# A change to a kernel

A Trainium2 kernel in Tile. Each change is traced through the code before it is run; then its result is given, and at the end why.

## The reference

~~~python
import numpy as np
import jax
import jax.numpy as jnp
def _softmax(x, axis=-1):
    return jax.nn.softmax(x, axis=axis)
def _gelu(x):
    return jax.nn.gelu(x, approximate=True)
def _silu(x):
    return jax.nn.silu(x)
def _sigmoid(x):
    return jax.nn.sigmoid(x)
def _layernorm(x, axis=-1, eps=1e-05):
    m = jnp.mean(x, axis=axis, keepdims=True)
    v = jnp.var(x, axis=axis, keepdims=True)
    return (x - m) / jnp.sqrt(v + eps)
def _scatter_add(tgt, idx, src, axis=0):
    return tgt.at[idx].add(src)
def _segment_sum(src, seg, n):
    return jax.ops.segment_sum(src, seg, n)
kernel_name = 'mk_gnn_preln_d1_gnn_r8_bad59f'
def setup_inputs(seed: int=0):
    np.random.seed(seed)
    _w = jnp.asarray
    def _rec_inputs():
        import jax
        import jax.numpy as jnp
        _gk = jax.random.key(seed)
        x = -0.0003713 + 1 * jax.random.normal(jax.random.fold_in(_gk, 1), (12500, 256), jnp.float32)
        src = jax.random.randint(jax.random.fold_in(_gk, 2), (200000,), 0, 12500, jnp.int32)
        dst = jnp.minimum((12500 * jax.random.uniform(jax.random.fold_in(_gk, 3), (200000,)) ** 2.0).astype(jnp.int32), 99999)
        _o = jnp.argsort(dst, stable=True)
        src = src[_o]
        dst = dst[_o]
        return (x, src, dst)
    x, src, dst = _rec_inputs()
    def _L0_gnn_setup():
        import jax, jax.numpy as jnp
        import numpy as np
        N, HID, HEADS = (6250, 256, 8)
        D = HID // HEADS
        E = 100000
        def _gnn_layer(x, edge_index, Wq, bq, Wk, bk, Wv, bv, Wskip, bskip, gamma, beta):
            n = x.shape[0]
            src, dst = (edge_index[0], edge_index[1])
            q = (x @ Wq + bq).reshape(n, HEADS, D)
            k = (x @ Wk + bk).reshape(n, HEADS, D)
            v = (x @ Wv + bv).reshape(n, HEADS, D)
            logits = jnp.einsum('ehd,ehd->eh', q[dst], k[src]) / jnp.sqrt(jnp.float32(D))
            seg_max = jax.ops.segment_max(logits, dst, num_segments=n)
            expv = jnp.exp(logits - seg_max[dst])
            denom = jax.ops.segment_sum(expv, dst, num_segments=n)
            attn = expv / denom[dst]
            agg = jax.ops.segment_sum(attn[:, :, None] * v[src], dst, num_segments=n)
            out = agg.reshape(n, HID) + (x @ Wskip + bskip)
            h = jax.nn.gelu(out, approximate=False)
            y = x + h
            mu = jnp.mean(y, axis=-1, keepdims=True)
            var = jnp.var(y, axis=-1, keepdims=True)
            return (y - mu) / jnp.sqrt(var + 1e-05) * gamma + beta
        key = jax.random.key(seed)
        ks = jax.random.split(key, 12)
        s = 0.02
        x = jax.random.normal(ks[0], (N, HID), dtype=jnp.float32)
        edge_index = jax.random.randint(ks[1], (2, E), 0, N, dtype=jnp.int64)
        Wq = jax.random.normal(ks[2], (HID, HID), dtype=jnp.float32) * s
        bq = jnp.zeros((HID,), dtype=jnp.float32)
        Wk = jax.random.normal(ks[3], (HID, HID), dtype=jnp.float32) * s
        bk = jnp.zeros((HID,), dtype=jnp.float32)
        Wv = jax.random.normal(ks[4], (HID, HID), dtype=jnp.float32) * s
        bv = jnp.zeros((HID,), dtype=jnp.float32)
        Wskip = jax.random.normal(ks[5], (HID, HID), dtype=jnp.float32) * s
        bskip = jnp.zeros((HID,), dtype=jnp.float32)
        gamma = jnp.ones((HID,), dtype=jnp.float32)
        beta = jnp.zeros((HID,), dtype=jnp.float32)
        return {'x': x, 'edge_index': edge_index, 'Wq': Wq, 'bq': bq, 'Wk': Wk, 'bk': bk, 'Wv': Wv, 'bv': bv, 'Wskip': Wskip, 'bskip': bskip, 'gamma': gamma, 'beta': beta}
    _L0_gnn_all = _L0_gnn_setup()
    _L0_gnn_in = {k: v for k, v in _L0_gnn_all.items() if k in ('Wq', 'bq', 'Wk', 'bk', 'Wv', 'bv', 'Wskip', 'bskip', 'gamma', 'beta')}
    del _L0_gnn_all
    return {'x': x, 'src': src, 'dst': dst, 'L0_gnn_Wq': _L0_gnn_in['Wq'], 'L0_gnn_bq': _L0_gnn_in['bq'], 'L0_gnn_Wk': _L0_gnn_in['Wk'], 'L0_gnn_bk': _L0_gnn_in['bk'], 'L0_gnn_Wv': _L0_gnn_in['Wv'], 'L0_gnn_bv': _L0_gnn_in['bv'], 'L0_gnn_Wskip': _L0_gnn_in['Wskip'], 'L0_gnn_bskip': _L0_gnn_in['bskip'], 'L0_gnn_gamma': _L0_gnn_in['gamma'], 'L0_gnn_beta': _L0_gnn_in['beta']}
def reference(x, src, dst, L0_gnn_Wq, L0_gnn_bq, L0_gnn_Wk, L0_gnn_bk, L0_gnn_Wv, L0_gnn_bv, L0_gnn_Wskip, L0_gnn_bskip, L0_gnn_gamma, L0_gnn_beta):
    import jax
    import jax.numpy as jnp
    def _L0_gnn_ref(x, edge_index, Wq, bq, Wk, bk, Wv, bv, Wskip, bskip, gamma, beta):
        import jax, jax.numpy as jnp
        import numpy as np
        N, HID, HEADS = (6250, 256, 8)
        D = HID // HEADS
        E = 100000
        def _gnn_layer(x, edge_index, Wq, bq, Wk, bk, Wv, bv, Wskip, bskip, gamma, beta):
            n = x.shape[0]
            src, dst = (edge_index[0], edge_index[1])
            q = (x @ Wq + bq).reshape(n, HEADS, D)
            k = (x @ Wk + bk).reshape(n, HEADS, D)
            v = (x @ Wv + bv).reshape(n, HEADS, D)
            logits = jnp.einsum('ehd,ehd->eh', q[dst], k[src]) / jnp.sqrt(jnp.float32(D))
            seg_max = jax.ops.segment_max(logits, dst, num_segments=n)
            expv = jnp.exp(logits - seg_max[dst])
            denom = jax.ops.segment_sum(expv, dst, num_segments=n)
            attn = expv / denom[dst]
            agg = jax.ops.segment_sum(attn[:, :, None] * v[src], dst, num_segments=n)
            out = agg.reshape(n, HID) + (x @ Wskip + bskip)
            h = jax.nn.gelu(out, approximate=False)
            y = x + h
            mu = jnp.mean(y, axis=-1, keepdims=True)
            var = jnp.var(y, axis=-1, keepdims=True)
            return (y - mu) / jnp.sqrt(var + 1e-05) * gamma + beta
        return _gnn_layer(x, edge_index, Wq, bq, Wk, bk, Wv, bv, Wskip, bskip, gamma, beta)
    edge_index = jnp.stack([src, dst])
    h = jnp.maximum(_layernorm(x, axis=-1), 0.0)
    x = x + _L0_gnn_ref(h, edge_index, L0_gnn_Wq, L0_gnn_bq, L0_gnn_Wk, L0_gnn_bk, L0_gnn_Wv, L0_gnn_bv, L0_gnn_Wskip, L0_gnn_bskip, L0_gnn_gamma, L0_gnn_beta)
    return x
~~~

## The kernel

This version passes the check below. Parts that the changes do not touch are left out, as marked.

~~~python
import math
from contextlib import ExitStack
import concourse.bass as bass
import concourse.tile as tile
from concourse import mybir
from concourse._compat import with_exitstack
from concourse.bass import ds
from concourse.masks import make_identity
F32 = mybir.dt.float32
F32R = mybir.dt.float32r
BF16 = mybir.dt.bfloat16
I32 = mybir.dt.int32
U8 = mybir.dt.uint8
AF = mybir.ActivationFunctionType
# ... lines 15 to 20 stand in the diff
P = 128
HEADS = 8
BIG = 1.0e38
OFF = 1 << 20
EPS = 1e-5
S = 8
K = 3
CH = K * P
WN = 64
# ... lines 30 to 34 left out
SURE = 50
PAD = 127.0
ROOM = 128
QT = 6
IN_RANGE = "every node's number in the tables made on the chip is clamped to the list of nodes"
@with_exitstack
def gnn_kernel(ctx: ExitStack, tc: tile.TileContext, x, src, dst, Wq, bq, Wk, bk, Wv, bv,
               Wskip, bskip, gamma, beta, out):
    nc = tc.nc
    N, HID = x.shape
    E = src.shape[0]
    D = HID // HEADS
    KC = HID // P
    SUMS = HEADS * (D + 1)
    KV = 2 * HID
    NBLK = N // P + 1
    NP = NBLK * P
    NB = next(n for n in (7, 6, 5, 4, 3, 2, 1) if NBLK % n == 0)
    assert HID % P == 0 and NP + P <= OFF and NBLK <= P and N > P
    dram = ctx.enter_context(tc.tile_pool(name="dram", bufs=1, space=DRAM))
    consts = ctx.enter_context(tc.tile_pool(name="consts", bufs=1))
# ... lines 56 to 60 left out
    w_s = consts.tile([P, KC, HID], F32, name="w_s")
# ... lines 62 to 70 left out
    def rows(t, a):
        return nc.scalar.dma_start(t, bass.AP(tensor=a.tensor, offset=a.offset,
                                              ap=[[0, t.shape[0]], [1, HID]]))
    def pieces(b3, b, scale):
        with tc.tile_pool(name="pcs", bufs=1) as pool:
            left = pool.tile([3, 3, HID], F32, name="left")
            t = pool.tile([3, 3, HID], BF16, name="piece")
            own = pool.tile([3, 2], F32, name="piece_of")
# ... lines 79 to 96 left out
    def transposed(pool, psum, h):
# ... lines 98 to 100 left out
        hT = pool.tile([P, KC, P], F32, name="hT")
# ... lines 102 to 112 left out
    def project():
        last, turned, products = None, None, []
# ... lines 115 to 121 left out
        with tc.tile_pool(name="proj_c", bufs=1) as cpool, \
                tc.tile_pool(name="proj", bufs=2) as pool, \
                tc.tile_pool(name="proj_ps", bufs=2, space=PSUM) as psum:
# ... lines 125 to 150 left out
            def prepare(g):
# ... lines 152 to 170 left out
                last = nc.vector.scalar_tensor_tensor(nr[:, :, 0], mv[:, :, 0], -1.0, nr[:, :, 1],
# ... lines 172 to 180 left out
            for g, (b0, n) in enumerate(zip(starts, sizes)):
# ... lines 182 to 199 left out
                for b in range(n):
                    hT, turned = transposed(pool, psum, h[:, b, :])
# ... lines 202 to 235 left out
    def finish(pool, psum, n, xt, sums, weights, h, b_s, bet, o):
# ... lines 237 to 242 left out
        for b in range(n):
            hT, _ = transposed(pool, psum, h[:, b, :])
# ... lines 245 to 262 left out
    NST = -(-(LEN + LEN // 128) // (CH - 1))
# ... lines 264 to 267 left out
    NT = NP + P
    NSLOT = (NBLK + S - 1) // 2 * 2
    assert NSLOT <= P
    pl = ctx.enter_context(tc.tile_pool(name="plan", bufs=1))
# ... lines 272 to 274 left out
    slot_row = pl.tile([1, NSLOT // 2, 4], I32, name="slot_row")
# ... lines 276 to 279 left out
    with tc.tile_pool(name="pln", bufs=1) as pool, tc.tile_pool(name="pln_e", bufs=1) as ep, \
            tc.tile_pool(name="pln_ps", bufs=1, space=PSUM) as psum:
# ... lines 282 to 290 left out
    with branch.Else():
# ... lines 292 to 295 left out
        with tc.tile_pool(name="gfin", bufs=2) as pool, \
                tc.tile_pool(name="gfin_c", bufs=1) as cpool, \
                tc.tile_pool(name="gfin_ps", bufs=2, space=PSUM) as psum:
# ... lines 299 to 302 left out
            for b0 in range(0, NBLK, NB):
                xt = pool.tile([P, NB, HID], F32, name="x_f")
                sums = pool.tile([P, NB, SUMS], F32, name="sums")
# ... lines 306 to 329 left out
def load_edges(nc, pool, a, E, C, fill, name):
    t = pool.tile([P, C], I32, name=name)
    full, rest = divmod(E, C)
# ... lines 333 to 346 left out
def make_plan(tc, pool, ep, psum, src, dst, N, LEN, NST, SLACK, NT, dram, ident, flag, idx, d0_row,
              slot_row, e_tab, pen_tab, products, bytes_x, bytes_row):
    nc = tc.nc
    E = src.shape[0]
    STEP = CH - 1
    C = -(-max(E, (S - 1) * LEN + SLACK + STEP * NST + 1) // P)
# ... lines 353 to 379 left out
    last = pool.tile([NST, S], F32, name="last")
# ... lines 381 to 391 left out
    step = pool.tile([NST, 1], F32, name="step")
    nc.gpsimd.iota(step, pattern=[[0, 1]], base=0, channel_multiplier=STEP,
                   allow_small_or_imprecise_dtypes=True)
# ... lines 395 to 427 left out
    turn = pool.tile([NST, S], F32, name="turn")
# ... lines 429 to 467 left out
    nc.vector.tensor_scalar(full, done, float(P), None, op0=OP.is_ge)
# ... lines 469 to 522 left out
    M = slot_row.shape[1] * 2
# ... lines 524 to 528 left out
    due = pool.tile([1, M], I32, name="due")
    nc.gpsimd.iota(due, pattern=[[1, M // 2], [0, 2]], base=0, channel_multiplier=0)
    nc.vector.tensor_scalar(due, due, FIN_RATE, None, op0=OP.mult)
    nc.vector.tensor_scalar(due, due, 5, None, op0=OP.arith_shift_right)
    late = pool.tile([1, 2, M], F32, name="late")
# ... lines 534 to 599 left out
def make_near(tc, near, near_n, late):
    nc = tc.nc
    with tc.tile_pool(name="near", bufs=1) as pool:
# ... lines 603 to 618 left out
        for out, count, first, w, twice, base in parts:
# ... lines 620 to 645 left out
            if base:
                ends = pool.tile([6 * S, 1], F32, name="near_e")
                nc.vector.tensor_sub(ends, pick[:, 3:4], pick[:, 5:6])
                nc.vector.tensor_scalar(out[:, ::w], grp[:, ::w], ends, None, op0=OP.mult)
def walk_streams(tc, N, HID, NST, KL, many, ident, idx, d0_row, slot_row, near, near_n, e_tab, pen_tab, h_tab,
                 kv_tab, q_pc, table, x, out, w_s, one_row, b_s3, b_o3, gam, eps):
    nc = tc.nc
    KV = kv_tab.shape[1]
    SUMS = HID + HEADS
    D = HID // HEADS
    SH = S * HEADS
    KC = HID // P
    NT = table.shape[1]
    NPAIR = slot_row.shape[1]
    tab = table.rearrange("s n d -> (s n) d")
    latest = {}
    def keep(ins):
        before = latest.get(ins.ins.engine)
        if before is not None:
            tc.add_manual_dep(ins.ins, before, mybir.DependencyInfo(
# ... lines 666 to 674 stand in the diff
        return a.rearrange("n d -> (n d)").bitcast(U8), 4 * d
    def at_byte(a, first, n, used):
        flat, size = a
        first = nc.s_assert_within(first, 0, flat.shape[0] - n * size,
                                   skip_runtime_bounds_check_because=IN_RANGE)
        return flat[ds(first, n * size)].rearrange("(n d) -> n d", d=size)[:, :4 * used]
    x_b, out_b, h_b, q_b, tab_b = (bytes_of(a) for a in (x, out, h_tab, q_pc, tab))
    row_b = [bytes_of(table[s]) for s in range(S)]
    BX, BR = 4 * HID, 4 * KV
    class Pair:
        own, depth = "", 2
        def __init__(self, pool, m, ps_h, ps_o, keep):
            self.pool, self.m, self.ps_h, self.ps_o, self.keep = pool, m, ps_h, ps_o, keep
        def places(self):
            self.sums = self.pool.tile([P, 2, SUMS], F32, name="sums")
# ... lines 690 to 692 left out
            self.g = self.sums.rearrange("p b d -> p (b d)")[:, :2 * HID].rearrange(
                "p (b d) -> p b d", b=2)
            self.y = self.o
        def fetch(self):
            self.places()
            rows = loaded(slot_row[0:1, self.m, 0:4], (S * NT - P) * BR)
            for b in range(2):
                self.rows_of(self.sums[:, b, :], tab_b, rows[2 + b], SUMS)
                self.rows_of(self.x[:, b, :], x_b, rows[b], HID)
                self.rows_of(self.h[:, b, :], h_b, rows[b], HID)
        def rows_of(self, t, tab, first, used):
            self.keep(nc.sync.dma_start(t.bitcast(U8), at_byte(tab, first, P, used)))
        def divisors(self):
            self.den = self.pool.tile([P, 2, HEADS], F32, name="den")
            self.keep(nc.vector.tensor_scalar(self.den, self.sums[:, :, :HEADS], 1e-30, None,
                                              op0=OP.max))
            self.keep(nc.vector.reciprocal(self.den, self.den))
        def turn(self):
            ps = self.ps_h()
            for b in range(2):
# ... lines 713 to 720 stand in the diff
                self.sums[:, :, HEADS:].rearrange("p b (h d) -> p b h d", h=HEADS),
                self.den[:, :, :, None].to_broadcast([P, 2, HEADS, D])))
        def skip(self):
            self.ps = self.ps_o()
            self.keep(nc.tensor.matmul(self.ps, one_row, b_s3, start=True, stop=False,
                                       skip_group_check=True))
            for b in range(2):
                for c in range(KC):
                    self.keep(nc.tensor.matmul(self.ps[:, b, :], self.hT[:, b, c, :], w_s[:, c, :],
                                               start=False, stop=False, skip_group_check=True))
        def add(self):
            for b in range(2):
                self.keep(nc.tensor.matmul(self.ps[:, b, :], ident, self.o[:, b, :], start=False,
                                           stop=True, skip_group_check=True))
        def gelu(self):
            self.keep(nc.scalar.activation(self.g, self.ps, AF.Gelu))
        def stats(self):
            self.keep(nc.vector.tensor_add(self.g, self.g, self.h))
            st = self.pool.tile([P, 2, 6], F32, name="st")
            self.mv = self.pool.tile([P, 2, 2], F32, name="mv" + self.own, bufs=self.depth)
            for b in range(2):
                self.keep(nc.vector.bn_stats(st[:, b, :], self.g[:, b, :]))
            for b in range(2):
                self.keep(nc.vector.bn_aggr(self.mv[:, b, :], st[:, b, :]))
        def root(self):
            self.rstd = self.pool.tile([P, 2], F32, name="rstd" + self.own, bufs=self.depth)
            self.keep(nc.scalar.activation(self.rstd, self.mv[:, :, 1], AF.Sqrt, bias=eps))
        def factors(self):
            self.nm = self.pool.tile([P, 2], F32, name="nm" + self.own, bufs=self.depth)
            self.keep(nc.vector.reciprocal(self.rstd, self.rstd))
            self.keep(nc.vector.scalar_tensor_tensor(self.nm, self.mv[:, :, 0], -1.0, self.rstd,
                                                     op0=OP.mult, op1=OP.mult))
        def normal(self):
            for b in range(2):
                self.keep(nc.scalar.activation(self.g[:, b, :], self.g[:, b, :], AF.Identity,
                                               scale=self.rstd[:, b:b + 1],
                                               bias=self.nm[:, b:b + 1]))
        def shifted(self):
            self.xb = hot_ps.tile([P, 2, HID], F32, name="ps_hot")
            self.keep(nc.tensor.matmul(self.xb, one_row, b_o3, start=True, stop=False,
                                       skip_group_check=True))
            for b in range(2):
                self.keep(nc.tensor.matmul(self.xb[:, b, :], ident, self.x[:, b, :], start=False,
                                           stop=True, skip_group_check=True))
        def scale(self):
            self.keep(nc.vector.tensor_mul(self.g, self.g,
                                           gam[:, None, :].to_broadcast([P, 2, HID])))
            self.keep(nc.vector.tensor_add(self.y, self.g, self.xb))
        def store(self, b):
            if b == 0 and not self.own:
# ... lines 771 to 781 stand in the diff
            self.x = room[:, 2 * SUMS:2 * SUMS + 2 * HID].rearrange("p (b d) -> p b d", b=2)
            self.h = room[:, 2 * SUMS + 2 * HID:2 * SUMS + 4 * HID].rearrange(
                "p (b d) -> p b d", b=2)
            self.o = self.g = self.sums[:, :, HEADS:]
            self.y = self.x
        def fetch_rows(self):
            self.places()
            rows = loaded(slot_row[0:1, self.m, 0:4], (S * NT - P) * BR)
            self.nodes, self.rows = rows[:2], rows[2:]
            for b, node in enumerate(self.nodes):
                self.rows_of(self.x[:, b, :], x_b, node, HID)
                self.rows_of(self.h[:, b, :], h_b, node, HID)
        def fetch_sums(self):
            for b, row in enumerate(self.rows):
                self.rows_of(self.sums[:, b, :], tab_b, row, SUMS)
    rest = []
    with ExitStack() as es:
        def pool_of(name, bufs, **kw):
            return es.enter_context(tc.tile_pool(name=name, bufs=bufs, **kw))
        one = pool_of("wk1", 1)
        gath = pool_of("gath", 1)
        early = pool_of("early", 3)
        hold = pool_of("hold", 2)
        hot = pool_of("hot", 2)
        work = pool_of("work", 2)
        fin = pool_of("fin", 2)
        qe_ps = pool_of("qe_ps", 2, space=PSUM)
        hot_ps = pool_of("hot_ps", 2, space=PSUM)
# ... lines 810 to 816 left out
        for i in range(2):
            t = one.tile([P, S, HEADS], F32, name=f"wden{i}")
            nc.vector.memset(t, 1.0)
            wden.append(t)
        def nodes(c):
            return loaded(d0_row[0:1, c * S:(c + 1) * S], (N - 1) * BR)
        dummy = one.tile([1, 2], F32, name="dummy")
        nc.vector.memset(dummy, 1.0)
        def table_of(function):
            keep(nc.scalar.activation(dummy[:, 1:2], dummy[:, 0:1], function))
        def tiles_of(c):
            return KL if c == NST - 1 else K
        rows = [[gath.tile([P, S, KV], F32, name=f"kv{i}{j}") for j in range(K)] for i in range(2)]
        ORDER = (1, 0, 2)
        turned = xt_ps.tile([P, CH + 2 * SH], F32, name="ps_x")
        step = [dict() for _ in range(NST + 3)]
# ... lines 833 to 863 left out
        def gather_next(c, j, part):
            if 0 <= c < NST - 2 and j < tiles_of(c + 2):
                gather(c + 2, j, range(2 * part, 2 * part + 2), latest[DVE] if part else None)
        def hot_e(c, i):
            if i == 0:
                step[c]["to_e"] = hot.tile([P, QT, CH], F32R, name="to_e")
            ps = hot_ps.tile([P, S * WN], F32, name="ps_hot")
# ... lines 871 to 874 left out
        def hot_n(c, j):
            n = near_n.shape[1]
            if j == 0:
                step[c]["to_n"] = hot.tile([P, K, n], F32, name="to_n", bufs=1)
            ps = hot_ps.tile([P, S * WN], F32, name="ps_hot")[:, :n]
            keep(nc.tensor.matmul(ps, step[c]["et"][:, j * P:(j + 1) * P], near_n, start=True,
                                  stop=True))
            keep(nc.scalar.activation(step[c]["to_n"][:, j, :], ps, AF.Relu, scale=-1.0,
                                      bias=ones))
        def spread(c, j, half):
            g = step[c]
            ps = qe_ps.tile([P, 2, 2, HID], F32, name="ps_qe")
            for a in range(2):
                for b in range(2):
                    i, at, w = rows_of(4 * half + 2 * a + b)
                    keep(nc.tensor.matmul(ps[:, b, a, :],
                                          g["to_e"][at:at + w, i, j * P:(j + 1) * P],
                                          g["qw"][at:at + w, i, :], start=True, stop=True))
            g["qe", half] = ps
        def times(c, j, half):
            g = step[c]
            k = g["kv"][j][:, 4 * half:4 * half + 4, :HID].rearrange("p (a b) d -> p a b d", a=2)
            keep(nc.vector.tensor_tensor(k, g["qe", half].rearrange("p b a d -> p a b d"), k,
                                         op=OP.mult))
        def total(c, j):
            g = step[c]
            if j == 0:
                g["L"] = work.tile([P, K, SH], F32, name="L")
            keep(nc.vector.tensor_reduce(g["L"][:, j, :].rearrange("p (s h) -> p s h", s=S),
                                         g["kv"][j][:, :, :HID].rearrange(
                                             "p s (h d) -> p s h d", h=HEADS),
                                         AX.X, OP.add))
        def turn(c, j):
            g = step[c]
            keep(nc.tensor.transpose(turned[:SH, j * P:(j + 1) * P], g["L"][:, j, :], ident))
            if j == 0:
                keep(nc.scalar.copy(turned[:SH, 0:1],
                                    low0 if c == 0 else step[c - 1]["M"][:, CH - 1:]))
        def maxima(c):
            g = step[c]
            n = tiles_of(c) * P
            X, R, pen = turned[:SH, :n], turned[SH:, :n], g["pen"]
            M = g["M"] = work.tile([SH, CH], F32, name="M")[:, :n]
            W = g["W"] = work.tile([SH, CH], F32, name="W", bufs=1)[:, :n]
            keep(nc.vector.tensor_tensor_scan(R, pen[:SH, :n], X, -BIG, op0=OP.add, op1=OP.max))
            keep(nc.vector.tensor_tensor_scan(mirrored(M, 0, n), mirrored(pen[SH:, :], 1, n),
                                              mirrored(R, 0, n), -BIG, op0=OP.add, op1=OP.max))
            keep(nc.vector.tensor_tensor(W, X, M, op=OP.subtract))
        def exponent(c):
            W = step[c]["W"]
            keep(nc.scalar.activation(W, W, AF.Exp))
# ... lines 926 to 928 left out
        def turn_back(c):
            for j in range(tiles_of(c)):
                keep(nc.tensor.transpose(weight(j).rearrange("p s h -> p (s h)"),
                                         step[c]["W"][:, j * P:(j + 1) * P], ident[:SH, :SH]))
        def carried(c):
            g = step[c]
            g["vw"] = [work.tile([P, S, SUMS], F32, name="vw", bufs=K) for _ in range(K)]
            keep(nc.scalar.copy(wden[c % 2][0:1], g["kv"][0][0:1, :, HID - HEADS:HID]))
        def weigh(c, j):
            g = step[c]
            t = g["vw"][j]
            wj = weight(j)
            keep(nc.vector.tensor_tensor(
                t[:, :, HEADS:].rearrange("p s (h d) -> p s h d", h=HEADS),
                wj[:, :, :, None].to_broadcast([P, S, HEADS, D]),
                g["kv"][j][:, :, HID:].rearrange("p s (h d) -> p s h d", h=HEADS), op=OP.mult))
            if j == 0:
# ... lines 946 to 959 stand in the diff
            ps = g["ps", i]
            for j in tiles:
                for s in streams:
# ... lines 963 to 976 stand in the diff
                for s in streams:
                    at = where(s)[1]
                    keep(nc.scalar.copy(step[c + 1]["kv"][0][0:1, s, HID - HEADS:],
                                        ps[at:at + 1, :]))
            for s in streams:
                _, at, w = where(s)
                keep(nc.sync.dma_start(at_byte(row_b[s], g["nodes"][s], USED[w], SUMS),
                                       g["sums"][at + 1:at + 1 + USED[w], i, :].bitcast(U8)))
        due = {}
        for m in range(NPAIR):
            due.setdefault(min(NST, FIN_FIRST + m * FIN_RATE // 32), []).append(m)
        assert all(len(ms) == 1 for c, ms in due.items() if c < NST)
        rest = due.get(NST - 1, []) + due.get(NST, [])
        extra = [m for m in rest if m >= SURE]
        rest = [m for m in rest if m < SURE]
# ... lines 992 to 996 left out
        for c in range(2):
            for j in range(tiles_of(c)):
# ... lines 999 to 1004 left out
        for half in range(2):
            spread(0, 0, half)
        for i in range(QT):
            hot_e(1, i)
        for j in range(K - 1):
            for half in range(2):
                times(0, j, half)
                spread(0, j + 1, half)
            total(0, j)
# ... lines 1014 to 1040 stand in the diff
                                 lambda: hot_ps.tile([P, 2, KC, P], F32, name="ps_hot"),
                                 lambda: ag_ps.tile([P, 2 * HID], F32, name="ps_a").rearrange(
                                     "p (b d) -> p b d", b=2),
                                 keep)
            if c + 2 < NST:
                windows(c + 2)
            for half in range(2):
                times(c, K - 1, half)
                gather_next(c - 1, 1, 1 + half)
                spread(c + 1, 0, half)
            if older:
                older.shifted()
            total(c, K - 1)
            gather_next(c - 1, 1, 3)
            if c:
                weigh(c - 1, K - 1)
                gather_next(c - 1, K - 1, 0)
            turn(c, K - 1)
            if older:
                older.scale()
                older.store(0)
                older.store(1)
            if pair:
                pair.fetch()
            maxima(c)
            gather_next(c - 1, K - 1, 1)
            if before:
                before.stats()
            if c:
                add_up(c - 1, 0, range(K - 1, K))
                add_up_products(c - 1, 1)
            exponent(c)
            turn_back(c)
            if c:
                add_up_results(c - 1, 1)
            if c:
                add_up(c - 1, 2)
            carried(c)
            for half in range(2):
                times(c + 1, 0, half)
                gather_next(c - 1, K - 1, 2 + half)
                spread(c + 1, 1, half)
            total(c + 1, 0)
            weigh(c, 1)
            gather_next(c, 0, 0)
            for j in range(K):
                hot_n(c, j)
            turn(c + 1, 0)
            if before:
                before.root()
            if pair:
                pair.turn()
                pair.divisors()
                pair.divide()
                pair.skip()
# ... lines 1096 to 1098 left out
            if pair:
                table_of(AF.Gelu)
                pair.add()
                pair.gelu()
            if pair or before:
                table_of(AF.Exp)
            for half in range(2):
                times(c + 1, 1, half)
                gather_next(c, 0, 1 + half)
                if tiles_of(c + 1) == K:
                    spread(c + 1, K - 1, half)
            total(c + 1, 1)
            gather_next(c, 0, 3)
            if before:
                before.factors()
            weigh(c, 0)
            gather_next(c, 1, 0)
# ... lines 1116 to 1131 stand in the diff
            add_up(c, 0, range(K - 1))
            if c + 2 < NST:
# ... lines 1134 to 1222 stand in the diff
            if i > 1:
                lasts[i - 2].scale()
                lasts[i - 2].store(0)
                lasts[i - 2].store(1)
        if extra:
            with tc.If(many > 0):
                for m in extra:
                    p = Pair(fin, m, lambda: hot_ps.tile([P, 2, KC, P], F32, name="ps_hot"),
                             lambda: ag_ps.tile([P, 2 * HID], F32, name="ps_a").rearrange(
                                 "p (b d) -> p b d", b=2), lambda ins: ins)
                    for stage in (p.fetch, p.turn, p.skip, p.divisors, p.divide, p.add, p.gelu,
                                  p.stats, p.root, p.factors, p.normal, p.shifted, p.scale):
                        stage()
                    for b in range(2):
                        p.store(b)
def walk_partitions(tc, src, dst, N, NP, HID, ident, flag, q_tab, kv_tab, table, dram):
    nc = tc.nc
    E = src.shape[0]
    KV = kv_tab.shape[1]
    D = HID // HEADS
    SUMS = HID + HEADS
    ROW = SUMS + HEADS
    T = 8
    C = -(-E // (P * T)) * T
# ... lines 1247 to 1252 left out
    edge = walk.enter_context(tc.tile_pool(name="edge", bufs=1))
    dst_i = load_edges(nc, edge, dst, E, C, N, "dst_g")
    src_i = load_edges(nc, edge, src, E, C, 0, "src_g")
    with tc.tile_pool(name="zero", bufs=1) as pool:
# ... lines 1257 to 1272 left out
    with tc.tile_pool(name="prep", bufs=1) as pool:
# ... lines 1274 to 1279 left out
        own = pool.tile([P, 1], F32, name="own")
        nc.gpsimd.iota(own, pattern=[[0, 1]], base=NP, channel_multiplier=1,
                       allow_small_or_imprecise_dtypes=True)
# ... lines 1283 to 1285 left out
        nc.vector.scalar_tensor_tensor(d, first, own, d, op0=OP.mult, op1=OP.add)
# ... lines 1287 to 1293 left out
    gath = walk.enter_context(tc.tile_pool(name="gath", bufs=3))
    acc = walk.enter_context(tc.tile_pool(name="acc", bufs=4))
    small = walk.enter_context(tc.tile_pool(name="small", bufs=3))
    loaded = {}
# ... lines 1298 to 1306 left out
        loaded[c] = (qt, kvt)
# ... lines 1308 to 1311 left out
    for c in range(NCHUNK):
# ... lines 1313 to 1324 left out
        nc.scalar.activation(
            pen[:, :SC].rearrange("p (h t) -> p h t", h=HEADS)[:, :, 1:],
            same[:, None, c * T:(c + 1) * T].to_broadcast([P, HEADS, T]), AF.Copy,
            scale=BIG, bias=-BIG)
        R = small.tile([P, HEADS, T + 1], F32, name="R")
        M = small.tile([P, HEADS, T + 1], F32, name="M")
# ... lines 1331 to 1364 left out
    with tc.tile_pool(name="mrg", bufs=1) as pool, \
            tc.tile_pool(name="mrg_ps", bufs=1, space=PSUM) as psum:
# ... lines 1367 to 1405 left out
        step = pool.tile([P, P], F32, name="step")
        nc.gpsimd.iota(step, pattern=[[-1, P]], base=0, channel_multiplier=1,
                       allow_small_or_imprecise_dtypes=True)
# ... lines 1409 to 1411 left out
        before = pool.tile([P, 2, P], F32, name="before")
# ... lines 1413 to 1432 left out
def sort_edges(tc, src_i, dst_i, sorted_d, ident, nblk):
    nc = tc.nc
    C = dst_i.shape[1]
    with tc.tile_pool(name="srt", bufs=1) as one, tc.tile_pool(name="srt2", bufs=2) as two, \
            tc.tile_pool(name="srt_ps", bufs=1, space=PSUM) as psum:
# ... lines 1438 to 1440 left out
        step = one.tile([P, P], F32, name="s_step")
        nc.gpsimd.iota(step, pattern=[[1, P]], base=0, channel_multiplier=-1,
                       allow_small_or_imprecise_dtypes=True)
        above = one.tile([P, P], F32, name="above")
        below = one.tile([P, P], F32, name="below")
        nc.vector.tensor_scalar(above, step, 0.0, None, op0=OP.is_gt)
        nc.vector.tensor_scalar(below, step, 0.0, None, op0=OP.is_lt)
# ... lines 1448 to 1484 left out
        with tc.For_i(0, C, 1) as i:
# ... lines 1486 to 1505 left out
            pair = two.tile([P, 2], I32, name="pair")
# ... lines 1507 to 1517 left out
def kernel(**inputs):
# ... lines 1519 to 1525 left out
    for name in _INS:
        a = _np.ascontiguousarray(inputs[name])
        arrays[f"in_{name}_dram"] = a
        args.append(nc.dram_tensor(f"in_{name}_dram", a.shape, _mybir.dt.from_np(a.dtype),
                                   kind="ExternalInput").ap())
    args.append(nc.dram_tensor("out_0_dram", inputs['x'].shape, _mybir.dt.float32,
# ... lines 1532 to 1536 left out
~~~

## The check

Each version is built for the chip and then run in the instruction-level simulator with its race detector on. The run must end, and the outputs must be finite and agree with the reference within bounds. A version can fail by a data race, a semaphore race, a deadlock, NaN or inf, wrong values, a read of memory that it has not written, or a refusal by the build. The simulator fills memory that was never written with NaN and refuses most reads of bytes that still belong to an earlier tile. Tile gives a tile its slot at its first write; tiles of one tag take their slots in the order in which the code first writes them, while other ready work may be reordered; a deadlock over slots is found when the kernel is built.

## Change 1, to the kernel above

~~~diff
--- before.py
+++ after.py
@@ -15,6 +15,7 @@
 OP = mybir.AluOpType
 AX = mybir.AxisListType
 SP = mybir.EngineType.SP
+POOL = mybir.EngineType.Pool
 DVE = mybir.EngineType.DVE
 PSUM = bass.MemoryType.PSUM
 DRAM = bass.MemoryType.DRAM
@@ -666,9 +667,9 @@
                 mybir.DependencyClass.NoSync, mybir.DependencyReason.DATA), reason="kept order")
         latest[ins.ins.engine] = ins.ins.name
         return ins
-    def loaded(a, most):
+    def loaded(a, most, engine=SP):
         return nc.values_load_multi_w_load_instructions(
-            a, engines=[SP], min_val=0, max_val=most,
+            a, engines=[engine], min_val=0, max_val=most,
             skip_runtime_bounds_check_because=IN_RANGE)[1]
     def bytes_of(a):
         n, d = a.shape
@@ -713,8 +714,10 @@
                 for c in range(KC):
                     self.keep(nc.tensor.transpose(ps[:, b, c, :], self.h[:, b, c * P:(c + 1) * P],
                                                   ident))
-            self.hT = self.pool.tile([P, 2, KC, P], F32, name="hT", bufs=1)
+            self.hT = self.turned_h()
             self.keep(nc.scalar.copy(self.hT, ps))
+        def turned_h(self):
+            return self.pool.tile([P, 2, KC, P], F32, name="hT", bufs=1)
         def divide(self):
             self.keep(nc.vector.tensor_mul(
                 self.o.rearrange("p b (h d) -> p b h d", h=HEADS),
@@ -771,11 +774,20 @@
                 self.nodes = loaded(slot_row[0:1, self.m, 0:2], (N - P) * BX)
             self.keep(nc.sync.dma_start(at_byte(out_b, self.nodes[b], P, HID),
                                         self.y[:, b, :].bitcast(U8)))
+        def store_aside(self):
+            nodes = loaded(slot_row[0:1, self.m, 0:2], (N - P) * BX, POOL)
+            for b in range(2):
+                self.keep(nc.gpsimd.dma_start(at_byte(out_b, nodes[b], P, HID),
+                                              self.y[:, b, :].bitcast(U8)))
     class Last(Pair):
-        own, depth = "_l", 4
-        def __init__(self, pool, m, room, ps_h, ps_o, keep):
+        own, depth = "_l", 5
+        def __init__(self, pool, m, room, early, ps_h, ps_o, keep):
             Pair.__init__(self, pool, m, ps_h, ps_o, keep)
-            self.room = room
+            self.room, self.early = room, early
+        def turned_h(self):
+            if not self.early:
+                return Pair.turned_h(self)
+            return self.room[:, :2 * KC * P].rearrange("p (b k d) -> p b k d", b=2, k=KC)
         def places(self):
             room = self.room
             self.sums = room[:, :2 * SUMS].rearrange("p (b d) -> p b d", b=2)
@@ -946,14 +958,16 @@
                 keep(nc.vector.tensor_tensor(t[:, :, :HEADS], wj, wden[c % 2], op=OP.mult))
             else:
                 keep(nc.vector.tensor_copy(t[:, :, :HEADS], wj))
+        def turns(c):
+            return range(K) if c < NST - 2 else (1, 0, 2)[:tiles_of(c)]
         def add_up(c, i, tiles=range(K)):
             add_up_products(c, i, tiles)
-            if tiles[-1] == tiles_of(c) - 1:
+            if tiles[-1] == turns(c)[-1]:
                 add_up_results(c, i)
         def add_up_products(c, i, tiles=range(K)):
             g = step[c]
             streams = [s for s in range(S) if where(s)[0] == i]
-            if tiles[0] == 0:
+            if tiles[0] == turns(c)[0]:
                 g["ps", i] = (hot_ps.tile([P, 2 * HID], F32, name="ps_hot")
                               if i == 1 or i == 2 and c > NST - 3 else
                               ag_ps.tile([P, 2 * HID], F32, name="ps_a"))[:, :SUMS]
@@ -963,14 +977,16 @@
                     _, at, w = where(s)
                     keep(nc.tensor.matmul(ps[at:at + w, :],
                                           g["to_n"][:, j, i * P + at:i * P + at + w],
-                                          g["vw"][j][:, s, :], start=j == 0,
-                                          stop=j == tiles_of(c) - 1, skip_group_check=True))
+                                          g["vw"][j][:, s, :], start=j == turns(c)[0],
+                                          stop=j == turns(c)[-1], skip_group_check=True))
         def add_up_results(c, i):
             g = step[c]
             streams = [s for s in range(S) if where(s)[0] == i]
             ps = g["ps", i]
             if i == 0:
-                g["sums"] = work.tile([P, 3, SUMS], F32, name="sums_w", bufs=1)
+                g["sums"] = (work.tile([P, 3, SUMS], F32, name="sums_w", bufs=1) if c < NST - 1
+                             else half_of(step[c - 1]["kv"][0], 1)[:, :3 * SUMS].rearrange(
+                                 "p (i d) -> p i d", i=3))
                 g["nodes"] = nodes(c)
             keep(nc.scalar.copy(g["sums"][:, i, :], ps))
             if c + 1 < NST:
@@ -1014,27 +1030,11 @@
             if j == 0:
                 nc.vector.memset(step[0]["kv"][0][0:1, :, HID - HEADS:], 0.0)
             turn(0, j)
-        assert len(rest) <= 4
-        lasts, banks = [], {}
-        def room(i):
-            if i % 2 == 0:
-                room.tile = rows[NST % 2][i // 2].rearrange("p s d -> p (s d)")
+        def half_of(t, i):
             half = S * KV // 2
-            return room.tile[:, i % 2 * half:i % 2 * half + half]
-        def bank(i):
-            def get():
-                if i % 2 == 0:
-                    banks[i // 2] = qe_ps.tile([P, 2, 2, HID], F32, name="ps_qe")
-                return banks[i // 2][:, i % 2]
-            return get
-        def last(i):
-            if i < len(rest):
-                lasts.append(Last(fin, rest[i], room(i),
-                                  lambda: hot_ps.tile([P, 2, KC, P], F32, name="ps_hot"),
-                                  bank(i), keep))
-                lasts[i].fetch_rows()
+            return t.rearrange("p s d -> p (s d)")[:, i * half:i * half + half]
         pair = before = older = None
-        for c in range(NST - 1):
+        for c in range(NST - 2):
             pair_next = None
             if c in due:
                 pair_next = Pair(fin, due[c][0],
@@ -1116,16 +1116,6 @@
             turn(c + 1, 1)
             if before:
                 before.normal()
-            if c == NST - 2:
-                if before:
-                    before.shifted()
-                    before.scale()
-                    before.store(0)
-                    before.store(1)
-                if pair_next:
-                    pair_next.fetch()
-                for i in range(4):
-                    last(i)
             if c + 2 < NST:
                 for i in range(QT // 2, QT):
                     hot_e(c + 2, i)
@@ -1134,89 +1124,142 @@
                 penalties(c + 2)
             if c + 3 < NST:
                 prefetch(c + 3)
-            if c == NST - 2:
-                weigh(c, K - 1)
-                add_up(c, 0, range(K - 1, K))
-                add_up(c, 1)
-                if pair_next:
-                    pair_next.turn()
-                    pair_next.skip()
-            if c == NST - 2:
-                add_up(c, 2)
-            older, before, pair = before if c < NST - 2 else None, pair, pair_next
+            older, before, pair = before, pair, pair_next
             if c > 1:
                 step[c - 2] = None
-        c = NST - 1
-        for j in range(tiles_of(c)):
-            if tiles_of(c) == K and j < 2:
-                times(c, K - 1, j)
-            hot_n(c, j)
-            if tiles_of(c) == K and j == 1:
-                total(c, K - 1)
-        if tiles_of(c) == K:
-            turn(c, K - 1)
-        maxima(c)
-        exponent(c)
-        if before:
-            before.stats()
-        if pair:
-            pair.divisors()
-            pair.divide()
-        turn_back(c)
-        carried(c)
-        if before:
-            before.root()
-        weigh(c, 0)
-        if before:
-            before.factors()
-        if pair:
-            table_of(AF.Gelu)
-            pair.add()
-            pair.gelu()
-        if before:
-            before.normal()
-            before.shifted()
-        for p in lasts[:1]:
-            p.turn()
-        for j in range(1, tiles_of(c) - 1):
-            weigh(c, j)
+        a, b = NST - 2, NST - 1
+        assert tiles_of(b) == 2 and a in due and len(rest) == 4 and older and before and pair
+        banks = []
+        def bank():
+            if not banks:
+                t = qe_ps.tile([P, 2, 2, HID], F32, name="ps_qe")
+                banks.extend((t[:, 1], t[:, 0]))
+            return banks.pop()
+        def last(m, t, i, early):
+            return Last(fin, m, half_of(t, i), early,
+                        lambda: hot_ps.tile([P, 2, KC, P], F32, name="ps_hot"), bank, keep)
+        kv = step[a]["kv"]
+        spare = rows[b % 2][K - 1]
+        late = last(due[a][0], spare, 0, False)
+        lasts = [last(rest[0], spare, 1, True), last(rest[1], kv[1], 0, False),
+                 last(rest[2], kv[1], 1, False), last(rest[3], kv[0], 0, False)]
+        pair.ps_o = bank
+        older.shifted()
+        for half in range(2):
+            times(a, K - 1, half)
+            gather_next(a - 1, 1, 1 + half)
+            spread(b, 0, half)
+        total(a, K - 1)
+        gather_next(a - 1, 1, 3)
+        weigh(a - 1, K - 1)
+        turn(a, K - 1)
+        older.scale()
+        older.store(0)
+        older.store(1)
+        pair.fetch()
+        maxima(a)
+        add_up(a - 1, 0, range(K - 1, K))
+        add_up_products(a - 1, 1)
+        exponent(a)
+        turn_back(a)
+        add_up_results(a - 1, 1)
+        add_up(a - 1, 2)
+        late.fetch_rows()
+        lasts[0].fetch_rows()
+        carried(a)
+        for half in range(2):
+            times(b, 0, half)
+            spread(b, 1, half)
+        total(b, 0)
+        weigh(a, 1)
+        for j in range(K):
+            hot_n(a, j)
+        turn(b, 0)
+        add_up_products(a, 0, (1,))
+        pair.turn()
+        late.fetch_sums()
+        lasts[1].fetch_rows()
+        lasts[2].fetch_rows()
+        for half in range(2):
+            times(b, 1, half)
+        total(b, 1)
+        pair.skip()
+        turn(b, 1)
+        weigh(a, 0)
+        lasts[3].fetch_rows()
+        late.turn()
+        late.skip()
+        weigh(a, 2)
+        maxima(b)
+        add_up_products(a, 0, (0,))
+        add_up_products(a, 1, (1, 0))
+        exponent(b)
+        before.stats()
+        add_up(a, 0, (2,))
+        add_up_products(a, 2, (1, 0))
+        turn_back(b)
+        add_up(a, 1, (2,))
+        add_up(a, 2, (2,))
+        carried(b)
+        for j in range(2):
+            hot_n(b, j)
+        lasts[0].turn()
+        lasts[0].skip()
+        weigh(b, 1)
+        pair.divisors()
+        pair.divide()
+        pair.add()
         for i in range(3):
-            add_up(c, i, range(tiles_of(c) - 1))
-        weigh(c, tiles_of(c) - 1)
+            add_up_products(b, i, (1,))
+        table_of(AF.Gelu)
+        pair.gelu()
+        weigh(b, 0)
         for i in range(3):
-            add_up(c, i, range(tiles_of(c) - 1, tiles_of(c)))
-        for p in lasts[:1]:
-            p.skip()
-        if before:
-            before.scale()
+            add_up(b, i, (0,))
         for p in lasts:
             p.fetch_sums()
-        if pair:
-            pair.stats()
-            pair.root()
-            pair.factors()
-            pair.normal()
-            pair.shifted()
-            pair.scale()
-            table_of(AF.Gelu)
-        for p in lasts[1:]:
-            p.turn()
-            p.skip()
-        for p in (before, pair):
-            if p:
-                p.store(0)
-                p.store(1)
-        for p in lasts:
-            p.divisors()
-            p.divide()
-            p.add()
+        late.divisors()
+        late.divide()
+        late.add()
+        late.gelu()
+        pair.stats()
+        lasts[1].turn()
+        lasts[1].skip()
+        late.stats()
+        table_of(AF.Sqrt)
+        ends = (before, pair, late)
+        for p in ends:
+            p.root()
+        for p in ends:
+            p.factors()
+        for p in ends:
+            p.normal()
+        lasts[2].turn()
+        lasts[2].skip()
+        for i, p in enumerate(ends):
+            p.shifted()
+            p.scale()
+            p.store_aside()
+            if i == 0:
+                lasts[3].turn()
+                lasts[3].skip()
+            elif i == 1:
+                lasts[0].divisors()
+                lasts[0].divide()
+                lasts[0].add()
+        table_of(AF.Gelu)
+        for i, p in enumerate(lasts):
+            if i:
+                p.divisors()
+                p.divide()
+                p.add()
             p.gelu()
         table_of(AF.Sqrt)
-        for i in range(len(lasts) + 2):
-            if i < len(lasts):
+        for i in range(6):
+            if i < 4:
                 lasts[i].stats()
                 lasts[i].root()
-            if 0 < i <= len(lasts):
+            if 0 < i <= 4:
                 lasts[i - 1].factors()
                 lasts[i - 1].normal()
                 lasts[i - 1].shifted()
~~~

### Trace

1. Hunks in order.
- `POOL` is added, and `loaded` takes an engine.
- `turn` gets `hT` through `turned_h`. Tag `hT` keeps `bufs=1`.
- `store_aside` stores through the GpSimd queue. `Last` has depth 5 and a flag `early`, which puts `hT` in `room[:, :512]`.
- `turns(c)` sets the accumulation order to (1,0,2) for the last two steps. It moves tile allocation, `start` and `stop`.
- `sums` of the last step moves into half 1 of `step[a]["kv"][0]`.
- `room`, `bank` and `last` are replaced by `half_of`, and the loop ends at `NST - 2`.
- The `c == NST - 2` blocks are removed.
- A new tail covers steps a and b. It touches `ps_qe` (2 slots), `ps_hot` (2), `ps_a`, `vw` (3), `to_n` (1), `hT` (1), `turned` and the kv tiles.

2. Room sizes. A kv tile has 8·512 = 4096 floats, so a half has 2048. `places` uses 528 + 512 + 512 = 1552. The new `sums` takes 792. The early `hT` takes floats 0..511, which overlap `sums` at 0..527. `lasts[0].turn()` and `skip()` both precede `fetch_sums`, which waits on the skip matmuls within one tile. `x` and `h` start at 528 and are untouched.

3. Are rooms overwritten before their last read?
- `kv[1]` of step a is fetched into after `weigh(a, 1)`. Its `times` and `total` ran in the last loop trip.
- `lasts[3].fetch_rows()` writes floats 528..1551 of `kv[0]`, after `weigh(a, 0)` and `carried(a)`.
- The b `sums` go to floats 2048..2839 of the same tile, disjoint from that room.
- `spare = rows[b % 2][2]` held step a-1's tile 2, last read by `weigh(a - 1, K - 1)`. `gather_next(a-1, 2, ·)` is a no-op because `2 < tiles_of(b)` is false, so dropping those calls loses nothing.
- `gather_next(a, ·)` fails `c < NST - 2`.
- Whether `step[c]["kv"]` is `rows[c % 2]` lies in lines left out.

4. Accumulation flags. For a, `turns` = (1,0,2). Group 0 runs `(1,)` with start, `(0,)`, then `add_up(a, 0, (2,))` with stop and results. Groups 1 and 2 run `(1, 0)` then `(2,)`. For b, `turns` = (1,0): `(1,)` starts and `(0,)` ends. Each group has its own tile, so no foreign `start` lands in an open bank.

5. Does `weigh(b, 0)` see the carry? `add_up_results(a, i)` writes `step[b]["kv"][0][0:1, s, HID - HEADS:]` for all three i before `carried(b)`. `total(b, 0)` has already read the k part, and `turn(b, 0)` overwrites column 0 of `turned` from `step[a]["M"]`, which `maxima(a)` wrote. The order matches the loop's.

6. `turned`. `maxima(b)` writes columns 0..255. By the shape `CH + 2 * SH`, the extra columns have room for two of the three tiles' weights, but `weight(j)` is left out. All three `weigh(a, ·)` precede `turn_back(b)`. `weigh(a, 2)` follows `turn(b, 1)`; the removed code also placed it after `turn(c + 1, 1)`, and both accesses are tracked on one tile.

7. `ps_qe`, two slots, tiles in first-write order.
- Q1 and Q2 come from `spread(b, 0, ·)`, each after a `times(a, 2, half)` frees a slot.
- Q3 and Q4 come from `spread(b, 1, ·)` and are read by `times(b, 1, ·)`.
- B1 comes from `pair.skip()` (half 0) after those reads. `late.skip()` takes half 1.
- B2 serves `lasts[0]` and `lasts[1]`.
- B3 is first written by `lasts[2].skip()` and needs B1 released. B1's readers `pair.gelu()` and `late.gelu()` stand earlier.
- `lasts[3]` takes B3's second half.

Each half is 512 floats, one bank. The Trainium skill, "PSUM — Partial Sum Buffer", states that `first_mm` clears only the bank containing the output, so the sibling group survives.

8. `ps_hot`, two slots. In the stretch around step a, the order is `older.xb`, (a-1,1), (a-1,2) if a-1 > NST-3 (false, so `ps_a`), three `hot_n(a)`, `pair.turn`, `late.turn`, (a,1), (a,2). Both (a,·) groups are released by their results before `hot_n(b, ·)`. Then come `lasts[0].turn`, (b,1), (b,2), released by `add_up(b, i, (0,))`, then `lasts[1].turn` and `lasts[2].turn`. Each `shifted` is followed at once by `scale`. At most two are live and no cycle forms.

9. `ps_a`. With `pair.ps_o = bank`, (a,0) is the only tile held from `add_up_products(a, 0, (1,))` to its results. `before.ps` was read by `gelu` in the loop. (b,0) follows the results of (a,0). Depth is left out, but demand is one at a time.

10. `hT`, one slot. `pair.turn/skip`, `late.turn/skip` and `lasts[1..3]` each skip before the next turn. `pair.skip` needs Q3's slot, freed by `times(b, 1, 0)`, which stands earlier.

11. `vw`, three slots. `weigh(b, 1)` follows every `add_up` of a. `carried(b)` declares three tiles but writes two; `vw[2]` of b was also unwritten before the change whenever `tiles_of(b)` was 2, which the new assert requires. `to_n` of b is written after a's last products. `W` of b follows `turn_back(a)`.

12. `fin`, two slots per tag. `pair.fetch()` follows `older.store`, so `before` and `pair` are the two live. `mv`, `rstd` and `nm` without a suffix have depth 2 for `before` and `pair`. The `_l` tags have depth 5 for `late` plus four lasts. `den` and `st` are consumed before the third allocation.

13. Table reads. `late.fetch_sums()` stands after the results of a-1. In the old code, `pair_next = due[a]` fetched in trip a after the same results and before a's own, so the same rows are needed. `pair.fetch()` keeps its loop place. The lasts fetch after b's results. The byte views derive from `table`; how Tile orders register-offset accesses is not printed.

14. `store_aside`. It issues a U8-to-U8 DMA from GpSimd with offsets loaded on `POOL`, the issuing engine. The source is SBUF: `y` is `o` or `x`, written by `scale`. Writes to `out` now come from two queues. The Trainium skill, "DMA: Bandwidth & Descriptors", states that nothing orders DMAs except completion semaphores, so order depends on Tile's tracking of `out`. `Last.store` uses `self.nodes` from `fetch_rows` on SP, now loaded earlier; five sets of four registers are live against four before.

15. The assert `tiles_of(b) == 2 and a in due and len(rest) == 4` depends on `KL`, `FIN_RATE` and `FIN_FIRST`, all left out. The passing code bounded `len(rest) <= 4`.

16. Weighing. No printed line gives a certain fault. The possible ones are the new assert or register pressure at build, a slot cycle hidden in the omitted lines, and a race on `out` between queues. The riskiest new access is B3 waiting on B1, closed by `late.gelu()` standing before `lasts[2].skip()`. The forecast is a pass.

Verdict before the run: it passes the check (chance of passing: 66 in 100).

### Result

The version passed the check. It also gave the right result on a Trainium2 chip.

## Why change 1 passed

A near version produced NaN or inf:

~~~text
NonfiniteError: st_22902 has 254 nonfinite elements, 33.07291666666667%
~~~

From that version to this one:

~~~diff
--- before.py
+++ after.py
@@ -1141,6 +1141,6 @@
         kv = step[a]["kv"]
         spare = rows[b % 2][K - 1]
-        late = last(due[a][0], spare, 0, True)
-        lasts = [last(rest[0], spare, 1, True), last(rest[1], kv[1], 0, True),
+        late = last(due[a][0], spare, 0, False)
+        lasts = [last(rest[0], spare, 1, True), last(rest[1], kv[1], 0, False),
                  last(rest[2], kv[1], 1, False), last(rest[3], kv[0], 0, False)]
         pair.ps_o = bank
~~~

The fragile place is the `early` flag of `Last`. With it set, `turned_h` returns `self.room[:, :2 * KC * P]`, floats 0..511, which overlap `self.sums = room[:, :2 * SUMS]`, floats 0..527. The rule comes from the code: an early `Last` must finish `turn` and `skip` before `fetch_sums`, or one of the two views overwrites the other before it is read.

`lasts[0]` obeys it. The other four take tag `hT`. The first line that matters is `late = last(due[a][0], spare, 0, False)`, because `late.fetch_sums()` stands before `late.turn()`.

The near version set `True` there. `late.turn()` then wrote transposed `h` over the fetched sums, and `divisors` read it as denominators. `h` comes from a ReLU, so many are zero, `OP.max` with `1e-30` and `reciprocal` give 1e30, and `bn_stats` overflows. The message fits: `st` has 128·2·6 = 1536 elements, 254 is 33.07% of 768, one `st[:, b, :]` half. It does not name the pair; `late` is likely. The second changed flag, on `lasts[1]`, falls on a pair whose `fetch_sums` also stands before its `turn`, so it has the same fault, met later; neither flag was run alone.

The trace in hindsight. Step 2 decided it: it counted the overlap of 0..511 with 0..527 and found `lasts[0].turn()` and `skip()` before `fetch_sums`. It never set down that `late` and `lasts[1]` to `lasts[3]` fetch sums before turning and are safe only through `False`; step 10 put them on tag `hT` without naming that risk. Step 16 therefore ranked B3 waiting on B1 as riskiest.

Two statements of the trace are false. Step 8 says that each `shifted` is followed at once by `scale`. In fact `older.scale()` stands many calls after `older.shifted()`, and in the closing loop a pair's `scale` follows the next pair's `shifted`, so two `ps_hot` tiles are live there, which the two slots allow. Step 14 counts five live sets of registers. In code order `late.fetch_sums()` is the last use of that pair's set and stands before `lasts[1].fetch_rows()`, and `store_aside` loads its own offsets, so at most four sets are needed at once.

Steps 3, 6, 9, 13 and 15 rested on left-out lines. The pass settles the new assert, the register load, slot cycles and the two queues writing `out`.

To carry over. When a change lets one scratch view overlap another in the same tile under a per-object flag, check for every flagged object that the overlapping view's last read precedes the other view's load in that object's own call order.
